# A change to a kernel

A Trainium2 kernel in raw Bass. Each change is traced through the code before it is run; then its result is given, and at the end why.

## The inputs

From the reference program:

~~~python
kernel_name = 'mk_conv_seq_d4_conv_nchw64_578b1a'
~~~

The reference program's inputs, by name, type and shape:

~~~text
x: float32 [4, 64, 64, 64]
L0_conv_dwh_w: float32 [64, 1, 3, 1]
L0_conv_dwh_b: float32 [64]
L0_conv_dww_w: float32 [64, 1, 1, 3]
L0_conv_dww_b: float32 [64]
L0_conv_conv_w: float32 [64, 64, 1, 1]
L0_conv_conv_b: float32 [64]
L0_conv_bn_g: float32 [64]
L0_conv_bn_b: float32 [64]
L0_conv_bn_m: float32 [64]
L0_conv_bn_v: float32 [64]
L0_conv_ln_g: float32 [64]
L0_conv_ln_b: float32 [64]
L0_conv_in_proj_w: float32 [256, 64]
L0_conv_convd_w: float32 [128, 1, 4]
L0_conv_convd_b: float32 [128]
L0_conv_x_proj_w: float32 [36, 128]
L0_conv_dt_proj_w: float32 [128, 4]
L0_conv_dt_proj_b: float32 [128]
L0_conv_A_log: float32 [128, 16]
L0_conv_Dp: float32 [128]
L0_conv_out_proj_w: float32 [64, 128]
L1_conv_hd_w: float32 [96, 64]
L1_conv_hm_in_w: float32 [384, 96]
L1_conv_hm_conv_w: float32 [192, 1, 4]
L1_conv_hm_conv_b: float32 [192]
L1_conv_hm_xproj_w: float32 [198, 192]
L1_conv_hm_dproj_w: float32 [192, 6]
L1_conv_hm_dproj_b: float32 [192]
L1_conv_hm_A_log: float32 [192, 96]
L1_conv_hm_D: float32 [192]
L1_conv_hm_out_w: float32 [96, 192]
L1_conv_hu_w: float32 [64, 96]
L1_conv_hn_gamma: float32 [64]
L1_conv_hn_beta: float32 [64]
L1_conv_hn_mean: float32 [64]
L1_conv_hn_var: float32 [64]
L1_conv_wd_w: float32 [96, 64]
L1_conv_wm_in_w: float32 [384, 96]
L1_conv_wm_conv_w: float32 [192, 1, 4]
L1_conv_wm_conv_b: float32 [192]
L1_conv_wm_xproj_w: float32 [198, 192]
L1_conv_wm_dproj_w: float32 [192, 6]
L1_conv_wm_dproj_b: float32 [192]
L1_conv_wm_A_log: float32 [192, 96]
L1_conv_wm_D: float32 [192]
L1_conv_wm_out_w: float32 [96, 192]
L1_conv_wu_w: float32 [64, 96]
L1_conv_wn_gamma: float32 [64]
L1_conv_wn_beta: float32 [64]
L1_conv_wn_mean: float32 [64]
L1_conv_wn_var: float32 [64]
L2_conv_w1: float32 [32, 64, 3, 3]
L2_conv_b1: float32 [32]
L2_conv_w2: float32 [9, 32, 1, 1]
L2_conv_b2: float32 [9]
L3_conv_in_proj_w: float32 [256, 64]
L3_conv_conv_w: float32 [128, 4]
L3_conv_conv_b: float32 [128]
L3_conv_x_proj_w: float32 [36, 128]
L3_conv_dt_proj_w: float32 [128, 4]
L3_conv_dt_proj_b: float32 [128]
L3_conv_A_log: float32 [128, 16]
L3_conv_D: float32 [128]
L3_conv_out_proj_w: float32 [64, 128]
L3_conv_proj_w: float32 [64, 64]
L3_conv_proj_b: float32 [64]
L3_conv_ln_g: float32 [64]
L3_conv_ln_b: float32 [64]
~~~

## The kernel

This version passes the check below. Parts that the changes do not touch are left out, as marked.

~~~python
from contextlib import ExitStack
import numpy as np
import concourse.bass as bass
from concourse import mybir
F32 = mybir.dt.float32
BF16 = mybir.dt.bfloat16
ALU = mybir.AluOpType
ACT = mybir.ActivationFunctionType
AX_X = mybir.AxisListType.X
B, C, H, W = 4, 64, 64, 64
L = H * W
NT = B * L
TOK = 512
ROWS = TOK // W
TPB = L // TOK
TILES = NT // TOK
HT = TILES // 2
HIST = 3
SLOT = HIST + TOK
PADR = 2 * H + 3
PADW = W + 2
D = 128
NS = 16
RANK = 4
DX = 192
NX = 96
RX = 6
EX = 96
JB = DX // 64
G16 = NX // 16
SEQ = 64
NSEQ = TOK // SEQ
RESET = 1.0e5
HALF_LOG = 0.5 * float(np.log(1.0e6))
def image_row(b2, rb):
    return b2 * (H + 1) + rb * ROWS
def phase_conv_norm(nc, sem, ident_in, w, x, seq_s, hn_s):
    with ExitStack() as ctx:
        def sb(name, shape):
            return ctx.enter_context(nc.sbuf_tensor("a_" + name, shape, F32))
        def ps(name, shape):
            return ctx.enter_context(nc.psum_tensor("a_" + name, shape, F32))
# ... lines 43 to 62 left out
        pc = ps("pc", [128, TOK])
        pm = ps("pm", [128, TOK])
        pv = ps("pv", [128, TOK])
        pb = ps("pb", [128, 512])
        DWH_B, DWW_B, CONV_B, BN_G, BN_B, BN_M, BN_V, LN_G, LN_B, TH, TW = 0, 1, 2, 3, 4, 5, 6, 7, 8, 9, 12
# ... lines 68 to 73 left out
        PREP = 12
        with nc.Block() as block:
            @block.sync
            def _(sp):
# ... lines 78 to 90 left out
                with sp.Fori(0, 2) as b2:
                    with sp.Fori(0, TPB) as rb:
# ... lines 93 to 99 left out
                        for g in range(2):
                            sp.dma_start(hn_s[:, bass.ds(b2 * TPB + rb + g * HT, 1), HIST:SLOT],
                                         hn[g * C:(g + 1) * C, :].unsqueeze(1)).then_inc(s_out, 16)
                        for g in range(2):
                            sp.dma_start(hn_s[:, bass.ds(b2 * TPB + rb + g * HT + 1, 1), 0:HIST],
                                         hn[g * C:(g + 1) * C, TOK - HIST:TOK].unsqueeze(1)).then_inc(s_out, 16)
                sp.wait_ge(s_out, 16 * (B + 6 * HT))
                for t in range(0, TILES, TPB):
# ... lines 108 to 112 left out
                def step(ins):
                    k[0] += 1
                    ins.then_inc(s_dve, 1)
                    dve.wait_ge(s_dve, k[0])
# ... lines 117 to 155 left out
            def _(act):
# ... lines 157 to 163 left out
                with act.Fori(0, HT) as i:
                    act.wait_ge(s_conv, i + 1)
                    act.wait_ge(s_out, i * 96 + 16 * B)
                    a.activation(seq[:], pc[:], ACT.Relu, bias=shift[:], scale=scale[:]).then_inc(s_seq, 1)
                    act.wait_ge(s_mean, i + 1)
                    a.activation(sq[:], pm[:], ACT.Square).then_inc(s_sq, 1)
# ... lines 170 to 174 left out
            def _(pe):
                t = nc.tensor
                pe.wait_ge(s_dve, 7)
                t.matmul(pb[:, 0:1], plain[:], sumb[:], start=True, stop=True).then_inc(s_bias, 1)
                pe.wait_ge(s_img, 16 * B)
                with pe.Fori(0, 2) as b2:
# ... lines 181 to 192 left out
def phase_mamba(nc, sem, ident_in, tag, w, u_s, res_s, out_s, reset, final):
    with ExitStack() as ctx:
        def sb(name, shape, dtype=F32):
            return ctx.enter_context(nc.sbuf_tensor(tag + name, shape, dtype))
        def ps(name, shape):
            return ctx.enter_context(nc.psum_tensor(tag + name, shape, F32))
        GV, LAG = 8, 4
        UB = 4
# ... lines 201 to 203 left out
        CB, DTB, DP, AL = 0, 1, 2, 3
# ... lines 205 to 238 left out
        dx = sb("dx", [D, 2, TOK])
        av = sb("av", [D, UB, TOK])
        bv = sb("bv", [D, UB, TOK])
# ... lines 242 to 252 left out
        pb = ps("pb", [128, 2, TOK])
        pc = ps("pc", [128, 2, TOK])
        py = ps("py", [128, 2, TOK])
# ... lines 256 to 263 left out
        s_bb, s_cb, s_a, s_c = (sem(tag + n) for n in ("b_bcast", "c_bcast", "decay", "c_copied"))
        s_b, s_h, s_g, s_y = (sem(tag + n) for n in ("dbx", "states", "c_times_h", "y_added"))
        s_st, s_yz, s_o = (sem(tag + n) for n in ("state_kept", "gated", "out_proj"))
        s_sq, s_var, s_rs, s_pn, s_tn = (sem(tag + n) for n in ("squares", "var", "rstd", "normed", "silu_tanh"))
        NW = 10 + (3 if final else 0)
        def tiles(eng):
            yield 0, 0, False, True
            with eng.Fori(0, TILES // 2 - 1) as m:
                for k in (1, 2):
                    yield m * 2 + k, k % 2, True, True
            yield TILES - 1, 1, True, False
        with nc.Block() as block:
# ... lines 276 to 287 left out
                def load_input(i, p):
                    sync.dma_start(u[0:C, p:p + 1, :], u_s[:, bass.ds(i, 1), :]).then_inc(s_u[p], 16)
                    sync.dma_start(u[C:128, p:p + 1, 0:SLOT - 1], u_s[:, bass.ds(i, 1), 1:SLOT]).then_inc(s_u[p], 16)
                def load_residual(i, p):
                    sync.dma_start(res[:, p, :], res_s[:, bass.ds(i * TOK, TOK)]).then_inc(s_res[p], 16)
                def store(i):
                    sync.dma_start(out_s[:, bass.ds(i * TOK, TOK)], ot[:]).then_inc(s_out, 16)
# ... lines 295 to 310 left out
            def _(dve):
                v = nc.vector
                k = [0]
                def step(ins):
                    k[0] += 1
                    ins.then_inc(s_prep, 1)
                    dve.wait_ge(s_prep, k[0])
# ... lines 318 to 350 left out
                def silu(T):
                    dve.wait_ge(s_tanh, 2 * T + 1)
                    v.tensor_scalar(v0[:], pf[:], cbh[:, 0:1], None, ALU.add).then_inc(s_v, 1)
                    dve.wait_ge(s_v, T + 1)
                    v.scalar_tensor_tensor(xc[:], th[:], 1.0, v0[:], ALU.add, ALU.mult).then_inc(s_xc, 1)
                def gates(T, tp):
                    dve.wait_ge(s_tanh, 2 * T + 2)
                    v.scalar_tensor_tensor(gate[:, tp], tg[:], 1.0, pg[:], ALU.add, ALU.mult).then_inc(s_gate, 1)
                def remainder(T, tp):
                    dve.wait_ge(s_hi, T + 1)
                    v.tensor_tensor(rest[:], pf[:], bc[:, tp], ALU.subtract).then_inc(s_rest, 1)
                def low(T, tp):
                    dve.wait_ge(s_mid, T + 1)
                    v.tensor_tensor(bc[32:64, tp], rest[32:64], bc[32:64, tp], ALU.subtract).then_inc(s_bc, 1)
                def steps(T, tp):
                    dve.wait_ge(s_sp, T + 1)
                    v.tensor_tensor(dt[:, tp], dt[:, tp], sp[:], ALU.add).then_inc(s_dt, 1)
                    dve.wait_ge(s_dt, T + 1)
                    v.tensor_tensor(dx[:, tp], dt[:, tp], xc[:], ALU.mult).then_inc(s_dx, 1)
                def gated(T, tp):
                    dve.wait_ge(s_y, (T + 1) * NS + GV)
                    v.tensor_tensor(yz[:], py[:, tp], gate[:, tp], ALU.mult).then_inc(s_yz, 1)
                def residual_ready(T, tp):
                    dve.wait_ge(s_res[tp], T * 8 + (16 if tp == 0 else 8))
                def out_plain(T, tp):
                    dve.wait_ge(s_o, T + 1)
                    dve.wait_ge(s_out, 16 * T + 16)
                    residual_ready(T, tp)
                    v.tensor_tensor(ot[:], py[0:C, tp], res[:, tp], ALU.add).then_inc(s_done, 1)
                def norm(T):
                    dve.wait_ge(s_rs, T + 1)
                    v.tensor_tensor(n3[:], n1[:], n2[:], ALU.mult).then_inc(s_pn, 1)
                    dve.wait_ge(s_pn, 3 * T + 1)
                    v.tensor_scalar(n1[:], n3[:], half[:, 1:2], half[:, 2:3], ALU.mult, ALU.add).then_inc(s_pn, 1)
                def out_silu(T, tp):
                    dve.wait_ge(s_tn, T + 1)
                    v.scalar_tensor_tensor(n3[:], n2[:], 1.0, n1[:], ALU.add, ALU.mult).then_inc(s_pn, 1)
                    dve.wait_ge(s_pn, 3 * T + 3)
                    dve.wait_ge(s_out, 16 * T + 16)
                    residual_ready(T, tp)
                    v.tensor_tensor(ot[:], n3[:], res[:, tp], ALU.add).then_inc(s_done, 1)
                def product(i, p, n):
                    un = i * NS + n
                    dve.wait_ge(s_bb, un + 1)
                    dve.wait_ge(s_h, un + 1)
                    v.tensor_tensor(bv[:, n % UB, :], pb[:, n % 2, :], dx[:, p], ALU.mult).then_inc(s_b, 1)
                def scan(i, n):
                    un = i * NS + n
                    dve.wait_ge(s_b, un + 3)
                    dve.wait_ge(s_a, un + 1)
                    v.tensor_tensor_scan(hs[:, n, :], av[:, n % UB, :], bv[:, n % UB, :], st[:, n:n + 1],
                                         ALU.mult, ALU.add).then_inc(s_h, 1)
                silu(0)
                gates(0, 0)
# ... lines 405 to 407 left out
                for i, p, before, behind in tiles(dve):
# ... lines 409 to 429 left out
                    scan(i, NS - 1)
                    dve.wait_ge(s_h, i * NS + NS + UB)
                    v.tensor_scalar(st[:], hs[:, :, TOK - 1], keep[:, bass.ds(i, 1)], None, ALU.mult).then_inc(s_st, 1)
                    dve.wait_ge(s_st, i + 1)
# ... lines 434 to 442 left out
            def _(act):
# ... lines 444 to 447 left out
                def tanhs(T):
                    act.wait_ge(s_xz, T + 1)
                    a.activation(th[:], pf[:], ACT.Tanh, bias=cbh[:, 0:1]).then_inc(s_tanh, 1)
                    a.activation(tg[:], pg[:], ACT.Tanh).then_inc(s_tanh, 1)
                def high(T, tp):
                    act.wait_ge(s_rows, T + 1)
                    a.activation(bc[:, tp], pf[:], ACT.Copy).then_inc(s_hi, 1)
                def softplus(T, tp):
                    act.wait_ge(s_dtp, T + 1)
                    a.activation(sp[:], pg[:], ACT.Abs, bias=cols[:, DTB:DTB + 1]).then_inc(s_act, 1)
                    a.activation(dt[:, tp], pg[:], ACT.Relu, bias=cols[:, DTB:DTB + 1])
                    act.wait_ge(s_act, 2 * T + 1)
                    a.activation(sp[:], sp[:], ACT.Exp, scale=-1.0).then_inc(s_act, 1)
                def middle(T, tp):
                    act.wait_ge(s_rest, T + 1)
                    a.activation(bc[0:64, tp], rest[0:64], ACT.Copy).then_inc(s_mid, 1)
                def log(T):
                    act.wait_ge(s_act, 2 * T + 2)
                    a.activation(sp[:], sp[:], ACT.Ln, bias=1.0).then_inc(s_sp, 1)
                def squares(T, tp):
                    act.wait_ge(s_o, T + 1)
                    a.activation(n1[:], py[0:C, tp], ACT.Identity, bias=half[:, 0:1])
                    a.activation(n2[:], py[0:C, tp], ACT.Square, bias=half[:, 0:1]).then_inc(s_sq, 1)
                def rsqrt(T, tp):
                    act.wait_ge(s_var, T + 1)
                    a.activation(n2[:], py[0:C, tp], ACT.Ln, bias=eps[0:C, :]).then_inc(s_sq, 1)
                    act.wait_ge(s_sq, 2 * T + 2)
                    a.activation(n2[:], n2[:], ACT.Exp, scale=-0.5).then_inc(s_rs, 1)
                def tanh_out(T):
                    act.wait_ge(s_pn, 3 * T + 2)
                    a.activation(n2[:], n1[:], ACT.Tanh).then_inc(s_tn, 1)
# ... lines 479 to 483 left out
                for i, p, before, behind in tiles(act):
                    act.wait_ge(s_dt, i + 1)
                    for n in range(NS):
                        un = i * NS + n
                        act.wait_ge(s_h, un + 1)
                        a.activation(av[:, n % UB, :], dt[:, p], ACT.Exp, scale=amat[:, n:n + 1]).then_inc(s_a, 1)
                        act.wait_ge(s_cb, un + 1)
                        act.wait_ge(s_g, un + 1)
                        a.activation(cv[:, n % UB, :], pc[:, n % 2, :], ACT.Copy).then_inc(s_c, 1)
                        if before and n == 6 and final:
                            squares(i - 1, 1 - p)
# ... lines 495 to 512 left out
            @block.gpsimd
            def _(pool):
                g = nc.gpsimd
                for i, p, before, behind in tiles(pool):
                    for n in range(NS):
                        un = i * NS + n
                        pool.wait_ge(s_h, un + 1 + UB)
                        pool.wait_ge(s_c, un + 3)
                        pool.wait_ge(s_y, un + 1)
                        g.tensor_tensor(gv[:, n % GV, :], hs[:, n, :], cv[:, n % UB, :], ALU.mult).then_inc(s_g, 1)
            @block.tensor
            def _(pe):
# ... lines 525 to 527 left out
                if final:
# ... lines 529 to 531 left out
                    pe.wait_ge(s_wps, 4)
                    t.matmul(pb[:, 0, 0:C], opw[:], pjc[:], start=True, stop=True).then_inc(s_wps, 1)
                pe.wait_ge(s_ready, 1)
                def in_proj(T, tp, first):
                    pe.wait_ge(s_u[tp], T * 16 + (32 if tp == 0 else 16))
                    if not first:
                        pe.wait_ge(s_rest, T)
                    for m in range(2):
                        t.matmul(pf[:], tapw[:, m, :], u[:, tp, 2 * m:2 * m + TOK], start=(m == 0), stop=(m == 1))
                def gate_proj(T, tp, first):
                    if not first:
                        pe.wait_ge(s_act, 2 * T)
                    t.matmul(pg[:], gatew[:], u[0:C, tp, HIST:SLOT], start=True, stop=True).then_inc(s_xz, 1)
                def x_proj(T):
                    pe.wait_ge(s_xc, T + 1)
                    t.matmul(pf[:], wbc[:].rearrange("p a n -> p (a n)"), xc[:], start=True, stop=True).then_inc(s_rows, 1)
                def dt_proj(T):
                    pe.wait_ge(s_gate, T + 1)
                    t.matmul(pg[:], wdt[:], xc[:], start=True, stop=True).then_inc(s_dtp, 1)
                def out_proj(T, tp):
                    pe.wait_ge(s_yz, T + 1)
                    t.matmul(py[0:C, tp], outT[:], yz[:], start=True, stop=True).then_inc(s_o, 1)
                def variance(T, tp):
                    pe.wait_ge(s_sq, 2 * T + 1)
                    t.matmul(py[:, tp], mean[:], n2[:], start=True, stop=True).then_inc(s_var, 1)
                def add(i, p, n):
                    pe.wait_ge(s_g, i * NS + n + 1 + UB)
                    t.matmul(py[:, p], ident[:], gv[:, n % GV, :], start=False, stop=(n == NS - 1),
                             skip_group_check=True).then_inc(s_y, 1)
# ... lines 561 to 564 left out
                for i, p, before, behind in tiles(pe):
                    pe.wait_ge(s_bc, i + 1)
                    for n in range(NS):
                        un = i * NS + n
                        pe.wait_ge(s_b, un + 1)
                        t.matmul(pb[:, n % 2, :], sel[:, n, :], bc[:, p], start=True, stop=True).then_inc(s_bb, 1)
                        pe.wait_ge(s_c, un + 1)
                        t.matmul(pc[:, n % 2, :], sel[:, NS + n, :], bc[:, p], start=True, stop=True).then_inc(s_cb, 1)
                        if n >= LAG:
                            add(i, p, n - LAG)
# ... lines 575 to 595 left out
def phase_axis(nc, sem, ident_in, tag, w, x_s, acc, vertical):
    with ExitStack() as ctx:
        def sb(name, shape, dtype=F32):
            return ctx.enter_context(nc.sbuf_tensor(tag + name, shape, dtype))
        def ps(name, shape):
            return ctx.enter_context(nc.psum_tensor(tag + name, shape, F32))
        JT = JB * TOK
# ... lines 603 to 610 left out
        TAP, CB, DTB, DP = 0, 4, 5, 6
# ... lines 612 to 627 left out
        dx = sb("dx", [128, 2, JB, TOK])
# ... lines 629 to 632 left out
        av = sb("av", [128, 2, JT])
        bv = sb("bv", [128, 4, JT])
        rv = sb("rv", [128, 4, JT])
        pf = ps("pf", [128, TOK])
        pb = ps("pb", [128, 2, TOK])
        pc = ps("pc", [128, 2, TOK])
        py = ps("py", [128, JB, TOK])
# ... lines 640 to 646 left out
        s_bb, s_cb, s_a, s_t = (sem(tag + n) for n in ("b_bcast", "c_bcast", "decay", "ratio_tanh"))
        s_b, s_rc, s_h, s_g, s_y = (sem(tag + n) for n in ("dbx", "ratio_c", "states", "product", "y_added"))
        s_yz, s_o, s_ac, s_done = (sem(tag + n) for n in ("gated", "out", "consts", "tile_done"))
        BC_FILLS = [[(0, g) for g in range(4)], [(1, g) for g in range(4)], [(0, 4), (1, 4), (0, 5), (1, 5)]]
        F_X, F_DT, F_BC = 0, JB, 2 * JB
        F_Z = F_BC + len(BC_FILLS)
        FRONT = F_O = F_Z + JB
        NF = FRONT + 1
        AT = HT
        LAG = 2
        def tiles(eng):
            with eng.Fori(0, 2) as b2:
                with eng.Fori(0, AT // 4) as rb:
                    for p in range(2):
                        yield b2, rb, p, b2 * (AT // 2) + rb * 2 + p
# ... lines 662 to 670 left out
        NW = 1 + 2 + 1 + 2 + 1 + 2 + 1 + 2 * (1 + 1 + 1 + 1)
        with nc.Block() as block:
            @block.sync
            def _(sp):
                def ld(dst, src):
                    sp.dma_start(dst, src).then_inc(s_w, 16)
# ... lines 677 to 689 left out
                def stack_pieces(T):
                    for m, fill in enumerate(BC_FILLS):
                        sp.wait_ge(s_low, 3 * T + m + 1)
                        if m == 2:
                            sp.wait_ge(s_rc, T * NX + 2)
                        for k, (kind, g) in enumerate(fill):
                            for a in range(3):
                                sp.dma_start(bc[32 * a:32 * a + 32, kind * G16 + g, :],
                                             pieces[32 * k:32 * k + 32, m, a, :]).then_inc(s_bc[m // 2], 16)
# ... lines 699 to 721 left out
            def _(dve):
                v = nc.vector
                k = [0]
                def step(ins):
                    k[0] += 1
                    ins.then_inc(s_prep, 1)
                    dve.wait_ge(s_prep, k[0])
# ... lines 729 to 774 left out
                def conv(T, base, first, j):
                    if j > 0 or not first:
                        dve.wait_ge(s_xc, T * JB + j)
                    dve.wait_ge(s_fe, base + F_X + j + 2)
                    for n in range(4):
                        src = xpad[:, :, n:n + SEQ]
                        tap = cols[:, j, TAP + n:TAP + n + 1]
                        if n == 0:
                            ins = v.tensor_scalar(seqs(cvb[:]), src, tap, cols[:, j, CB:CB + 1], ALU.mult, ALU.add)
                        else:
                            dve.wait_ge(s_cv, (T * JB + j) * 3 + n)
                            ins = v.scalar_tensor_tensor(seqs(cvb[:]), src, tap, seqs(cvb[:]), ALU.mult, ALU.add)
                        ins.then_inc(s_cv if n < 3 else s_v, 1)
                def silu(T, j):
                    dve.wait_ge(s_v, T * JB + j + 1)
                    dve.wait_ge(s_th, T * JB + j + 1)
                    v.scalar_tensor_tensor(xc[:, j, :], th[:], 1.0, cvb[:], ALU.add, ALU.mult).then_inc(s_xc, 1)
                def gates(T, tp, j):
                    dve.wait_ge(s_tz, T * JB + j + 1)
                    v.scalar_tensor_tensor(gate[:, tp, j, :], tz[:], 1.0, pf[:], ALU.add, ALU.mult).then_inc(s_fe, 1)
                def steps(T, tp):
                    dtt, sf = dt[:, tp], sfx[:, tp]
                    dve.wait_ge(s_sp, T + 1)
                    v.tensor_tensor(dtt, dtt, sf, ALU.add).then_inc(s_dt, 1)
                    dve.wait_ge(s_dt, T + 1)
                    v.tensor_tensor(dx[:, tp], dtt, xc[:], ALU.mult)
                    for j in range(JB):
                        last = v.tensor_tensor_scan(sf[:, j, :], mask[:], dtt[:, j, :], 0.0, ALU.mult, ALU.add)
                    last.then_inc(s_pf, 1)
                    dve.wait_ge(s_pf, 3 * T + 1)
                    v.memset(dtt.rearrange("p j (s l) -> p j s l", l=SEQ)[:, :, :, 0], RESET)
                    s4 = sf.rearrange("p j (s l) -> p j s l", l=SEQ)
                    v.tensor_copy(tot[:], s4[:, :, :, SEQ - 1]).then_inc(s_pf, 1)
                    dve.wait_ge(s_pf, 3 * T + 2)
                    for j in range(JB):
                        last = v.tensor_tensor(s4[:, j], s4[:, j], tot[:, j, :].unsqueeze(2).broadcast_to([128, NSEQ, SEQ]),
                                               ALU.subtract)
                    last.then_inc(s_pf, 1)
                    dve.wait_ge(s_pf, 3 * T + 3)
                    v.memset(mark[:, 8:9], 0.0).then_inc(s_rdy, 1)
                def remainder(T, base, m):
                    if m > 0:
                        dve.wait_ge(s_low, 3 * T + m)
                    dve.wait_ge(s_hi, 3 * T + m + 1)
                    v.tensor_tensor(rest[:], pf[:], pieces[:, m, 0, :], ALU.subtract).then_inc(s_fe, 1)
                def low(T, m):
                    dve.wait_ge(s_mid, 3 * T + m + 1)
                    v.tensor_tensor(pieces[:, m, 2, :], rest[:], pieces[:, m, 1, :], ALU.subtract).then_inc(s_low, 1)
                def unit(i, p, q, n):
                    un = i * NX + q * 16 + n
                    b3 = bv[:, n % 4, :].rearrange("p (j t) -> p j t", j=JB)
                    r3 = rv[:, n % 4, :].rearrange("p (j t) -> p j t", j=JB)
                    dve.wait_ge(s_bb, un + 1)
                    dve.wait_ge(s_g, un + 1)
                    v.tensor_tensor(b3, dx[:, p], pb[:, n % 2, :].unsqueeze(1).broadcast_to([128, JB, TOK]),
                                    ALU.mult).then_inc(s_b, 1)
                    dve.wait_ge(s_t, un + 1)
                    dve.wait_ge(s_cb, un + 1)
                    v.scalar_tensor_tensor(r3, r3, 1.0, pc[:, n % 2, :].unsqueeze(1).broadcast_to([128, JB, TOK]),
                                           ALU.add, ALU.mult).then_inc(s_rc, 1)
                    dve.wait_ge(s_a, un + 1)
                    dve.wait_ge(s_b, un + 3)
                    v.tensor_tensor_scan(bv[:, n % 4, :], av[:, n % 2, :], bv[:, n % 4, :], 0.0,
                                         ALU.mult, ALU.add).then_inc(s_h, 1)
                for j in range(JB):
                    conv(0, 0, True, j)
                    silu(0, j)
                steps(0, 0)
                for m in range(3):
                    remainder(0, 0, m)
                    low(0, m)
                for j in range(JB):
                    gates(0, 0, j)
                for b2, rb, p, i in tiles(dve):
                    for n in range(16):
                        unit(i, p, 0, n)
                        for j in range(JB):
                            if n == 6 + 2 * j:
                                silu(i + 1, j)
                            if n == 4 + 2 * j:
                                conv(i + 1, FRONT + NF * i, False, j)
                    steps(i + 1, 1 - p)
                    with dve.Fori(1, G16 - 1) as q:
                        for n in range(16):
                            unit(i, p, q, n)
                    for n in range(16):
                        unit(i, p, G16 - 1, n)
                        for m in range(3):
                            if n == 1 + 3 * m:
                                remainder(i + 1, FRONT + NF * i, m)
                            if n == 3 + 3 * m:
                                low(i + 1, m)
                        for j in range(JB):
                            if n == 10 + 2 * j:
                                gates(i + 1, 1 - p, j)
                    dve.wait_ge(s_y, (i + 1) * NX + 4)
                    v.tensor_tensor(gate[:, p], gate[:, p], py[:], ALU.mult).then_inc(s_yz, 1)
                    dve.wait_ge(s_o, i + 1)
                    v.memset(mark[:, 10:11], 0.0).then_inc(s_fe, 1)
                    if vertical:
                        v.memset(mark[:, 9:10], 0.0).then_inc(s_done, 1)
                    else:
                        v.tensor_tensor(tz[:], tz[:], xt[:, p, :], ALU.add).then_inc(s_ac, 1)
                        dve.wait_ge(s_ac, i + 1)
                        image = acc[:, bass.ds(1 + b2 * (H + 1) + (rb * 2 + p) * ROWS, ROWS), 1:1 + W]
                        v.tensor_tensor(image, image, tz[:].rearrange("p (r c) -> p r c", c=W),
                                        ALU.add).then_inc(s_done, 1)
            @block.scalar
            def _(act):
                a = nc.scalar
                act.wait_ge(s_prep, 1)
                act.wait_ge(s_w, 16 * NW)
                a.activation(bsc[:, 3:4], bn[:, 3:4], ACT.Ln, bias=consts[:, 1:2]).then_inc(s_act, 1)
                act.wait_ge(s_act, 1)
                a.activation(bsc[:, 3:4], bsc[:, 3:4], ACT.Exp, scale=-0.5).then_inc(s_aexp, 1)
                act.wait_ge(s_aexp, 2)
                a.activation(amat[:], amat[:], ACT.Exp).then_inc(s_aexp, 1)
                act.wait_ge(s_done, 2)
                def copy(T, base, first, j):
                    act.wait_ge(s_ff, base + F_X + j + 1)
                    if j > 0 or not first:
                        act.wait_ge(s_v, T * JB + j)
                    a.activation(xpad[:, :, HIST:HIST + SEQ], pf[:].rearrange("p (s l) -> p s l", l=SEQ),
                                 ACT.Copy).then_inc(s_fe, 1)
                def tanh_x(T, first, j):
                    if j > 0 or not first:
                        act.wait_ge(s_xc, T * JB + j)
                    act.wait_ge(s_v, T * JB + j + 1)
                    a.activation(th[:], cvb[:], ACT.Tanh).then_inc(s_th, 1)
                def tanh_z(T, base, j):
                    act.wait_ge(s_ff, base + F_Z + j + 1)
                    act.wait_ge(s_done, T + 1)
                    a.activation(tz[:], pf[:], ACT.Tanh).then_inc(s_tz, 1)
                def softplus(T, base, tp, j):
                    act.wait_ge(s_ff, base + F_DT + j + 1)
                    a.activation(sfx[:, tp, j, :], pf[:], ACT.Abs, bias=cols[:, j, DTB:DTB + 1]).then_inc(s_act, 1)
                    a.activation(dt[:, tp, j, :], pf[:], ACT.Relu, bias=cols[:, j, DTB:DTB + 1]).then_inc(s_fe, 1)
                    act.wait_ge(s_act, 2 * JB * T + 2 * j + 2)
                    a.activation(sfx[:, tp, j, :], sfx[:, tp, j, :], ACT.Exp, scale=-1.0).then_inc(s_act, 1)
                def log(T, tp):
                    act.wait_ge(s_act, 2 * JB * T + 2 * JB + 1)
                    a.activation(sfx[:, tp], sfx[:, tp], ACT.Ln, bias=1.0).then_inc(s_sp, 1)
                def high(T, base, m):
                    act.wait_ge(s_ff, base + F_BC + m + 1)
                    a.activation(pieces[:, m, 0, :], pf[:], ACT.Copy).then_inc(s_hi, 1)
                def middle(T, base, m):
                    act.wait_ge(s_fe, base + F_BC + m + 2)
                    a.activation(pieces[:, m, 1, :], rest[:], ACT.Copy).then_inc(s_mid, 1)
                def unit(i, p, q, n):
                    un = i * NX + q * 16 + n
                    at = q * 16 + n
                    act.wait_ge(s_y, un + 1)
                    for j in range(JB):
                        ins = a.activation(rv[:, n % 4, j * TOK:(j + 1) * TOK], sfx[:, p, j, :], ACT.Tanh,
                                           bias=consts[:, 0:1], scale=amh[:, j, bass.ds(at, 1)])
                    ins.then_inc(s_t, 1)
                    act.wait_ge(s_h, un + 1)
                    for j in range(JB):
                        ins = a.activation(av[:, n % 2, j * TOK:(j + 1) * TOK], dt[:, p, j, :], ACT.Exp,
                                           scale=amat[:, j, bass.ds(at, 1)])
                    ins.then_inc(s_a, 1)
                for j in range(JB):
                    copy(0, 0, True, j)
                    tanh_x(0, True, j)
                for j in range(JB):
                    softplus(0, 0, 0, j)
                log(0, 0)
                for m in range(3):
                    high(0, 0, m)
                    middle(0, 0, m)
                for j in range(JB):
                    tanh_z(0, 0, j)
                for b2, rb, p, i in tiles(act):
                    base = FRONT + NF * i
                    act.wait_ge(s_rdy, i + 1)
                    for n in range(16):
                        unit(i, p, 0, n)
                        for j in range(JB):
                            if n == 5 + 2 * j:
                                tanh_x(i + 1, False, j)
                            if n == 4 + 2 * j:
                                copy(i + 1, base, False, j)
                            if n == 12 + j:
                                softplus(i + 1, base, 1 - p, j)
                    log(i + 1, 1 - p)
                    with act.Fori(1, G16 - 1) as q:
                        for n in range(16):
                            unit(i, p, q, n)
                    for n in range(16):
                        unit(i, p, G16 - 1, n)
                        for m in range(3):
                            if n == 1 + 3 * m:
                                high(i + 1, base, m)
                            if n == 3 + 3 * m:
                                middle(i + 1, base, m)
                        for j in range(JB):
                            if n == 10 + 2 * j:
                                tanh_z(i + 1, base, j)
                    act.wait_ge(s_ff, base + NF)
                    if vertical:
                        rows = acc[:, bass.ds(1 + b2 * (H + 1), H), bass.ds(1 + (rb * 2 + p) * NSEQ, NSEQ)]
                        a.activation(rows.rearrange("p h w -> p w h"), pf[:].rearrange("p (w h) -> p w h", h=H),
                                     ACT.Identity, bias=bsc[:, 1:2], scale=bsc[:, 0:1]).then_inc(s_o, 1)
                    else:
                        a.activation(tz[:], pf[:], ACT.Identity, bias=bsc[:, 1:2], scale=bsc[:, 0:1]).then_inc(s_o, 1)
            @block.gpsimd
            def _(pool):
                for b2, rb, p, i in tiles(pool):
                    with pool.Fori(0, G16) as q:
                        for n in range(16):
                            un = i * NX + q * 16 + n
                            pool.wait_ge(s_rc, un + 3)
                            pool.wait_ge(s_h, un + 3)
                            nc.gpsimd.tensor_tensor(rv[:, n % 4, :], rv[:, n % 4, :], bv[:, n % 4, :],
                                                    ALU.mult).then_inc(s_g, 1)
            @block.tensor
            def _(pe):
                t = nc.tensor
                pe.wait_ge(s_w, 16 * NW)
                t.matmul(pf[:, 0:2 * DX], down2, inT, start=True, stop=True).then_inc(s_wps, 1)
                for kk in range(JB):
                    t.matmul(py[:, kk, 0:DX], xpr2[:, kk].rearrange("r g d -> r (g d)"), dtT, start=True,
                             stop=True).then_inc(s_wps, 1)
                for j in range(JB):
                    t.matmul(pb[:, j % 2, (j // 2) * 64:(j // 2) * 64 + 64], outw2[:, j].rearrange("e g d -> e (g d)"),
                             upT, start=True, stop=True).then_inc(s_wps, 1)
                def front_free(base, f):
                    pe.wait_ge(s_fe, base + f + 1)
                def in_proj(base, tp, j):
                    front_free(base, F_X + j if j < JB else F_Z + j - JB)
                    xin = xt[:, tp, :]
                    if vertical:
                        xin = xin.rearrange("p (h w) -> p w h", w=NSEQ)
                    t.matmul(pf[:].rearrange("p (a b) -> p a b", b=SEQ) if vertical else pf[:], inw[:, j, :], xin,
                             start=True, stop=True).then_inc(s_ff, 1)
                def dt_proj(T, base, j):
                    if j == 0:
                        pe.wait_ge(s_xc, T * JB + JB)
                    front_free(base, F_DT + j)
                    for kk in range(JB):
                        mm = t.matmul(pf[:], wdt[:, kk, j, :], xc[:, kk, :], start=(kk == 0), stop=(kk == JB - 1))
                    mm.then_inc(s_ff, 1)
                def bc_proj(base, m):
                    front_free(base, F_BC + m)
                    for kk in range(JB):
                        mm = t.matmul(pf[:], wbc[:, kk, 4 * m:4 * m + 4].rearrange("p s g n -> p (s g n)"),
                                      xc[:, kk, :], start=(kk == 0), stop=(kk == JB - 1))
                    mm.then_inc(s_ff, 1)
                def spread(i, q, n):
                    un = i * NX + q * 16 + n
                    lhsT = sel[:, n % 16].rearrange("p g d -> p (g d)")
                    pe.wait_ge(s_b, un + 1)
                    t.matmul(pb[:, n % 2, :], lhsT, bc[:, bass.ds(q + n // 16, 1), :].squeeze(1),
                             start=True, stop=True).then_inc(s_bb, 1)
                    pe.wait_ge(s_rc, un + 1)
                    t.matmul(pc[:, n % 2, :], lhsT, bc[:, bass.ds(q + (G16 + n // 16), 1), :].squeeze(1),
                             start=True, stop=True).then_inc(s_cb, 1)
                def add(i, q, n):
                    pe.wait_ge(s_g, i * NX + q * 16 + n + 5)
                    for j in range(JB):
                        mm = t.matmul(py[:, j, :], ident[:], rv[:, n % 4, j * TOK:(j + 1) * TOK], start=False,
                                      stop=True, skip_group_check=True)
                    mm.then_inc(s_y, 1)
                def open_tile(i):
                    for j in range(JB):
                        t.matmul(py[:, j, :], diag_d[:, j, :], xc[:, j, :], start=True, stop=False, skip_group_check=True)
# ... lines 1041 to 1053 left out
                for b2, rb, p, i in tiles(pe):
# ... lines 1055 to 1058 left out
                        spread(i, 0, n + 1)
                        if n >= LAG:
                            add(i, 0, n - LAG)
                        for j in range(JB):
                            if n == 3 and j == 0:
                                pe.wait_ge(s_x[1 - p], 32 * (b2 * (AT // 4) + rb) + 32 * (p + 1))
                            if n == 3 + 2 * j:
                                in_proj(base, 1 - p, j)
                            if n == 11 + j:
                                dt_proj(i + 1, base, j)
                    with pe.Fori(1, G16 - 1) as q:
                        for n in range(16):
                            spread(i, q, n + 1)
                            add(i, q, n - LAG)
                    for n in range(16):
                        if n < 15:
                            spread(i, G16 - 1, n + 1)
                        add(i, G16 - 1, n - LAG)
                        for j in range(JB):
                            if n == 9 + 2 * j:
                                in_proj(base, 1 - p, JB + j)
                            if n == 3 * j:
                                bc_proj(base, j)
                    for n in range(16 - LAG, 16):
                        add(i, G16 - 1, n)
                    pe.wait_ge(s_yz, i + 1)
                    front_free(base, F_O)
                    for j in range(JB):
                        mm = t.matmul(pf[:], wo[:, j, :], gate[:, p, j, :], start=(j == 0), stop=(j == JB - 1))
                    mm.then_inc(s_ff, 1)
                    pe.wait_ge(s_bc[0], 16 * 24 * (i + 2))
                    spread(i + 1, 0, 0)
                    open_tile(i + 1)
def phase_filter(nc, sem, ident_in, w, acc, x_s, slots_s):
    with ExitStack() as ctx:
        def sb(name, shape):
            return ctx.enter_context(nc.sbuf_tensor("f_" + name, shape, F32))
        def ps(name, shape):
            return ctx.enter_context(nc.psum_tensor("f_" + name, shape, F32))
        MID, K9, BLK = C // 2, 9, TOK // 128
        ident = sb("ident", [128, 128])
        w1T = sb("w1T", [128, K9, MID])
        w1 = sb("w1", [128, K9, 2, MID])
# ... lines 1102 to 1122 left out
        s_h, s_h1, s_h2, s_l, s_d = sem("f_conv1"), sem("f_biased"), sem("f_leaky"), sem("f_logits"), sem("f_dve_step")
        s_lx, s_ex, s_p, s_t, s_wt = sem("f_shifted"), sem("f_exp"), sem("f_softmax"), sem("f_transposed"), sem("f_weights_t")
        s_wb, s_pr, s_sum = sem("f_weight_bcast"), sem("f_product"), sem("f_summed")
        NW = 1 + 2 * 3 + 1
        OUTS = 6
        with nc.Block() as block:
            @block.sync
            def _(sp):
# ... lines 1131 to 1136 left out
                with sp.Fori(0, 2) as b2:
                    with sp.Fori(0, TPB) as rb:
                        i = b2 * TPB + rb
                        sp.wait_ge(s_done, i + 2)
                        for g in range(2):
                            q = slice(g * C, (g + 1) * C)
                            t = b2 * TPB + rb + g * HT
                            sp.dma_start(x_s[:, bass.ds(t * TOK, TOK)], ot[q, :]).then_inc(s_out, 16)
                            sp.dma_start(slots_s[:, bass.ds(t, 1), HIST:SLOT], ot[q, :].unsqueeze(1)).then_inc(s_out, 16)
                            sp.dma_start(slots_s[:, bass.ds(t + 1, 1), 0:HIST],
                                         ot[q, TOK - HIST:TOK].unsqueeze(1)).then_inc(s_out, 16)
                sp.dma_start(slots_s[:, 0, 0:HIST], zero[:]).then_inc(s_out, 16)
                sp.wait_ge(s_out, 16 * OUTS * (HT + 1) + 16)
            @block.vector
            def _(dve):
                v = nc.vector
                k = [0]
                def step(ins):
                    k[0] += 1
                    ins.then_inc(s_prep, 1)
                    dve.wait_ge(s_prep, k[0])
# ... lines 1158 to 1169 left out
                STEPS = 4
                with dve.Fori(0, 2) as b2:
                    with dve.Fori(0, TPB) as rb:
# ... lines 1173 to 1177 left out
                        v.tensor_tensor(lg[:], pl[:, 0:BLK * 2 * K9].rearrange("p (m n) -> p m n", n=K9),
                                        b2r[:].unsqueeze(1).broadcast_to([128, BLK * 2, K9]), ALU.add).then_inc(s_d, 1)
                        dve.wait_ge(s_d, i * STEPS + 1)
                        v.tensor_reduce(mx[:], lg[:], AX_X, ALU.max).then_inc(s_d, 1)
# ... lines 1182 to 1214 left out
            def _(act):
                a = nc.scalar
                act.wait_ge(s_w, 16 * NW)
                with act.Fori(0, HT) as i:
                    act.wait_ge(s_h, i + 1)
                    a.activation(h1[:], ph[0:2 * MID, :], ACT.Identity, bias=b1[:]).then_inc(s_h1, 1)
                    act.wait_ge(s_lx, i + 1)
                    a.activation(ex[:], lg[:], ACT.Exp).then_inc(s_ex, 1)
                    act.wait_ge(s_t, i + 1)
                    a.activation(wt[:], pt[0:2 * K9, :], ACT.Copy).then_inc(s_wt, 1)
            @block.tensor
            def _(pe):
                t = nc.tensor
                def conv(i, r):
                    if not isinstance(i, int) or i > 0:
                        pe.wait_ge(s_h1, i)
                    for n in range(K9):
                        mm = t.matmul(ph[0:2 * MID, :], w1[:, n].rearrange("p g m -> p (g m)"),
                                      acc[:, bass.ds(r + n // 3, ROWS), n % 3:n % 3 + W],
                                      start=(n == 0), stop=(n == K9 - 1))
                    mm.then_inc(s_h, 1)
                def weights(i, next_row):
                    pe.wait_ge(s_h2, i + 1)
# ... lines 1238 to 1244 left out
                    for m in range(BLK):
                        mm = t.matmul(pt[0:2 * K9, m * 128:(m + 1) * 128],
                                      lg[:, 2 * m:2 * m + 2, :].rearrange("p g n -> p (g n)"), ident[:],
                                      start=True, stop=True)
                    mm.then_inc(s_t, 1)
                    pe.wait_ge(s_wt, i + 1)
                    for n in range(K9):
# ... lines 1252 to 1261 left out
def phase_clear(nc, sem, acc):
    s_clear = sem("acc_cleared")
    with nc.Block() as block:
        @block.vector
        def _(dve):
            nc.vector.memset(acc[:], 0.0).then_inc(s_clear, 1)
            dve.wait_ge(s_clear, 1)
def build(nc, ins, out):
    seq_s = nc.dram_tensor("seq_s", [C, NT], F32).ap()
    hn_s = nc.dram_tensor("hn_s", [C, TILES + 1, SLOT], F32).ap()
    first_s = nc.dram_tensor("first_s", [C, NT], F32).ap()
    filt_s = nc.dram_tensor("filt_s", [C, NT], F32).ap()
    slots_s = nc.dram_tensor("slots_s", [C, TILES + 1, SLOT], F32).ap()
    ident = ins["ident"]
    def part(prefix):
        return {k[len(prefix):]: v for k, v in ins.items() if k.startswith(prefix)}
    def run(phase, *args, **kw):
        with nc.cleanup_on_exit():
            phase(nc, lambda name: nc.alloc_semaphore(name=name), *args, **kw)
    run(phase_conv_norm, ident, ins, ins["x"], seq_s, hn_s)
    run(phase_mamba, ident, "m0_", part("M0_"), hn_s, seq_s, first_s, reset=True, final=False)
    with nc.sbuf_tensor("acc", [128, PADR, PADW], F32) as acc:
# ... lines 1284 to 1290 left out
    def cc(*xs):
        return np.ascontiguousarray(np.concatenate([x.reshape(x.shape[0], -1) for x in xs], axis=1))
# ... lines 1293 to 1298 left out
    def mamba(tag, p, taps, convb, dp):
        out[tag + "inT"] = t(a[p + "in_proj_w"].T)
        out[tag + "cols"] = cc(a[p + convb], a[p + "dt_proj_b"], a[p + dp], a[p + "A_log"])
        out[tag + "xpT"] = t(a[p + "x_proj_w"].T)
        out[tag + "xpr"] = t(a[p + "x_proj_w"][0:RANK])
        out[tag + "dtT"] = t(a[p + "dt_proj_w"].T)
        out[tag + "outT"] = t(a[p + "out_proj_w"].T)
        out[tag + "taps"] = t(a[p + taps].reshape(D, 4).T)
# ... lines 1307 to 1330 left out
def kernel(**inputs):
# ... lines 1332 to 1335 left out
    for name, a in layouts(inputs).items():
        arrays[f"in_{name}"] = a
        ins[name] = nc.dram_tensor(f"in_{name}", a.shape, mybir.dt.from_np(a.dtype), kind="ExternalInput").ap()
    out = nc.dram_tensor("out_0", (C, NT), F32, kind="ExternalOutput").ap()
# ... lines 1340 to 1344 left out
~~~

## The check

Each version is built for the chip and then run in the instruction-level simulator with its race detector on. The run must end, and the outputs must be finite and agree with the reference within bounds. A version can fail by a data race, a semaphore race, a deadlock, NaN or inf, wrong values, a read of memory that it has not written, or a refusal by the build. The simulator fills memory that was never written with NaN and refuses most reads of bytes that still belong to an earlier tile.

## Change 1, to the kernel above

~~~diff
--- before.py
+++ after.py
@@ -820,22 +820,27 @@
                 def low(T, m):
                     dve.wait_ge(s_mid, 3 * T + m + 1)
                     v.tensor_tensor(pieces[:, m, 2, :], rest[:], pieces[:, m, 1, :], ALU.subtract).then_inc(s_low, 1)
-                def unit(i, p, q, n):
+                def pair(i, p, q, n):
                     un = i * NX + q * 16 + n
-                    b3 = bv[:, n % 4, :].rearrange("p (j t) -> p j t", j=JB)
-                    r3 = rv[:, n % 4, :].rearrange("p (j t) -> p j t", j=JB)
-                    dve.wait_ge(s_bb, un + 1)
-                    dve.wait_ge(s_g, un + 1)
-                    v.tensor_tensor(b3, dx[:, p], pb[:, n % 2, :].unsqueeze(1).broadcast_to([128, JB, TOK]),
-                                    ALU.mult).then_inc(s_b, 1)
-                    dve.wait_ge(s_t, un + 1)
-                    dve.wait_ge(s_cb, un + 1)
-                    v.scalar_tensor_tensor(r3, r3, 1.0, pc[:, n % 2, :].unsqueeze(1).broadcast_to([128, JB, TOK]),
-                                           ALU.add, ALU.mult).then_inc(s_rc, 1)
-                    dve.wait_ge(s_a, un + 1)
-                    dve.wait_ge(s_b, un + 3)
-                    v.tensor_tensor_scan(bv[:, n % 4, :], av[:, n % 2, :], bv[:, n % 4, :], 0.0,
-                                         ALU.mult, ALU.add).then_inc(s_h, 1)
+                    for m in range(2):
+                        k4 = (n + m) % 4
+                        dve.wait_ge(s_bb, un + m + 1)
+                        dve.wait_ge(s_g, un + m + 1)
+                        v.tensor_tensor(bv[:, k4, :].rearrange("p (j t) -> p j t", j=JB), dx[:, p],
+                                        pb[:, m, :].unsqueeze(1).broadcast_to([128, JB, TOK]),
+                                        ALU.mult).then_inc(s_b, 1)
+                    for m in range(2):
+                        r3 = rv[:, (n + m) % 4, :].rearrange("p (j t) -> p j t", j=JB)
+                        dve.wait_ge(s_t, un + m + 1)
+                        dve.wait_ge(s_cb, un + m + 1)
+                        v.scalar_tensor_tensor(r3, r3, 1.0, pc[:, m, :].unsqueeze(1).broadcast_to([128, JB, TOK]),
+                                               ALU.add, ALU.mult).then_inc(s_rc, 1)
+                    for m in range(2):
+                        k4 = (n + m) % 4
+                        dve.wait_ge(s_a, un + m + 1)
+                        dve.wait_ge(s_b, un + m + 3)
+                        v.tensor_tensor_scan(bv[:, k4, :], av[:, m, :], bv[:, k4, :], 0.0,
+                                             ALU.mult, ALU.add).then_inc(s_h, 1)
                 for j in range(JB):
                     conv(0, 0, True, j)
                     silu(0, j)
@@ -846,8 +851,8 @@
                 for j in range(JB):
                     gates(0, 0, j)
                 for b2, rb, p, i in tiles(dve):
-                    for n in range(16):
-                        unit(i, p, 0, n)
+                    for n in range(0, 16, 2):
+                        pair(i, p, 0, n)
                         for j in range(JB):
                             if n == 6 + 2 * j:
                                 silu(i + 1, j)
@@ -855,14 +860,14 @@
                                 conv(i + 1, FRONT + NF * i, False, j)
                     steps(i + 1, 1 - p)
                     with dve.Fori(1, G16 - 1) as q:
-                        for n in range(16):
-                            unit(i, p, q, n)
-                    for n in range(16):
-                        unit(i, p, G16 - 1, n)
+                        for n in range(0, 16, 2):
+                            pair(i, p, q, n)
+                    for n in range(0, 16, 2):
+                        pair(i, p, G16 - 1, n)
                         for m in range(3):
-                            if n == 1 + 3 * m:
+                            if n == 2 + 4 * m:
                                 remainder(i + 1, FRONT + NF * i, m)
-                            if n == 3 + 3 * m:
+                            if n == 4 + 4 * m:
                                 low(i + 1, m)
                         for j in range(JB):
                             if n == 10 + 2 * j:
@@ -950,7 +955,7 @@
                     for n in range(16):
                         unit(i, p, 0, n)
                         for j in range(JB):
-                            if n == 5 + 2 * j:
+                            if n == 7 + 2 * j:
                                 tanh_x(i + 1, False, j)
                             if n == 4 + 2 * j:
                                 copy(i + 1, base, False, j)
@@ -963,9 +968,9 @@
                     for n in range(16):
                         unit(i, p, G16 - 1, n)
                         for m in range(3):
-                            if n == 1 + 3 * m:
+                            if n == 1 + 4 * m:
                                 high(i + 1, base, m)
-                            if n == 3 + 3 * m:
+                            if n == 4 + 4 * m:
                                 middle(i + 1, base, m)
                         for j in range(JB):
                             if n == 10 + 2 * j:
@@ -984,7 +989,7 @@
                         for n in range(16):
                             un = i * NX + q * 16 + n
                             pool.wait_ge(s_rc, un + 3)
-                            pool.wait_ge(s_h, un + 3)
+                            pool.wait_ge(s_h, un + (4 if n % 2 == 0 else 3))
                             nc.gpsimd.tensor_tensor(rv[:, n % 4, :], rv[:, n % 4, :], bv[:, n % 4, :],
                                                     ALU.mult).then_inc(s_g, 1)
             @block.tensor
@@ -1077,7 +1082,7 @@
                         for j in range(JB):
                             if n == 9 + 2 * j:
                                 in_proj(base, 1 - p, JB + j)
-                            if n == 3 * j:
+                            if n == 4 * j:
                                 bc_proj(base, j)
                     for n in range(16 - LAG, 16):
                         add(i, G16 - 1, n)
~~~

### Trace

1. Hunks in order.
 - DVE `unit` becomes `pair`: two products, two ratio ops, two scans. It touches `bv`, `rv`, `av`, `dx`, `pb`, `pc` and `s_bb, s_g, s_b, s_t, s_cb, s_rc, s_a, s_h`.
 - The DVE first block steps n by 2, with silu at 6, 8, 10 and conv at 4, 6, 8 unchanged.
 - The DVE middle loop and last block step by 2. In the last block `remainder` is at n = 2, 6, 10 (was 1, 4, 7), `low` at 4, 8, 12 (was 3, 6, 9), and gates stay at 10, 12, 14.
 - ACT `tanh_x` is at 7, 9, 11 (was 5, 7, 9).
 - ACT `high` is at 1, 5, 9 and `middle` at 4, 8, 12. `tanh_z` stays at 10, 12, 14.
 - Pool waits `s_h` at un+4 for even n.
 - PE `bc_proj` is at 0, 4, 8 (was 0, 3, 6). The z `in_proj` stays at 9, 11, 13.

2. Starting counts. The old unit waited `s_b, un + 3` after its own product, so `s_b` starts at 2 and reads un+3 once product un is done. Pool's un+3 waits give `s_rc` and `s_h` the same start of 2. `add` waits `s_g` at un+5, so `s_g` starts at 4. The end wait `(i + 1) * NX + 4` gives `s_y` a start of 4. The prep lines that do this are left out, but the printed waits agree.

3. Does the second product of a pair get its inputs? Take un even. Product un+1 needs `s_bb` at un+2, which is `spread(un+1)` in PE trip un. That spread waits `s_b` at un+2 (product un-1) and then `s_rc` at un+2 (ratio un-1), both in the previous pair. Before it PE ran `add(un-3)`, whose pool step is odd and needs scan un-3. That closes.
 `spread(un+2)` rewrites `pb` bank 0 only after `s_b` = un+3, which is product un, so the bank is not read and written together. `pc` follows the same way through `s_rc`.

4. ACT inside a pair. Unit un+1 waits `s_y` at un+2 (add un-3) and `s_h` at un+2 (scan un-1). Both come before the pair. `av[:, m, :]` is free by then and `s_a` un+2 is reachable. `bv` slot (un+1)%4 is guarded by `s_g` un+2, pool step un-3. The scan's `s_b` un+m+3 covers its own product.

5. Pool's new wait: even un needs scan un+1. No step of that pair waits on pool un, since the latest one needed is un-3. The last trip of a block is n = 15, which is odd and waits un+3. No cycle here.

6. First block interleave. `copy(0)` sits after ACT unit 4 and needs `in_proj(0)` of PE trip 3, which does not need pair 4. Unit 5 follows and pair 4 ends, then conv 0. `copy(1)` after unit 6 waits for conv 0, which comes before pair 6. `tanh_x(0)` after unit 7 waits for conv 0, and silu 0 after pair 6 waits for that tanh. `copy(2)` after unit 8 needs conv 1, issued after pair 6. `tanh_x(1)` at 9 needs silu 0 and conv 1; `tanh_x(2)` at 11 needs silu 1 and conv 2, both after pair 8. silu 2 comes after pair 10.
 `dt_proj(0)` in PE trip 11 needs silu 2. Pair 10 needs only spreads 10 and 11, issued in trips 9 and 10. Softplus 0, 1, 2 after units 12, 13, 14 use dt_proj of trips 11, 12, 13, all reachable. This block closes, and the move of `tanh_x` is what makes it fit.

7. Last block, first fill. `bc_proj(0)` is in PE trip 0, `high(0)` after unit 1, `remainder(0)` after pair 2, `middle(0)` after unit 4 (before unit 5), and `low(0)` after pair 4. Each wait looks back, so it closes. Second fill: `bc_proj(1)` in trip 4 needs remainder 0; `high(1)` after unit 5; `remainder(1)` after pair 6; `middle(1)` after unit 8; `low(1)` after pair 8. It closes. Third fill: `bc_proj(2)` in trip 8 needs remainder 1; `high(2)` after unit 9; `remainder(2)` after pair(10).

8. Who needs `remainder(2)`? F_X = 0, F_DT = 3, F_BC = 6, F_Z = 9, FRONT = 12, NF = 13. Increments of `s_fe` per tile are 3 copies, 3 softplus, 3 remainders, 3 gates and 1 memset, which makes 13. `middle` waits base+F_BC+m+2, so after remainder m the count is base+8+m. With remainders 0 and 1 done it stands at base+9.
 PE trip 9 calls `in_proj(base, 1 - p, JB + 0)`, hence `front_free(base, F_Z)`, a wait for base+10. That value arrives only with `remainder(2)`. The PE line that sets `base` is left out; ACT's `base = FRONT + NF * i` and the DVE argument `FRONT + NF * i` give the counting.

9. Can `remainder(2)` be reached? It follows `pair(i, p, G16 - 1, 10)` on DVE. That pair's second product waits `s_bb` at un+2 (un for n = 10), which is `spread(11)`. PE issues `spread(i, G16 - 1, n + 1)` for 11 in trip 10, after trip 9's `in_proj`. The in_proj waits for base+10, that for remainder 2, that for product 11, that for spread 11, and that sits behind the in_proj on PE's queue. The cycle is closed.
 Could another increment of `s_fe` fill the gap? The next are the gates, after `remainder(2)` in DVE order, and ACT has no `s_fe` increment in this block. None can.

10. A second cycle crosses ACT. `tanh_z(0)` after unit 10 waits `s_ff` at base+F_Z+1 from that same in_proj, and unit 11 comes behind it, while pair 10 needs `s_t` and `s_a` of unit 11. Before the change remainder 2 stood after unit 7, ahead of trip 9, so the old order had no such loop. Later tiles repeat it, but tile i = 0 already stops.

11. Remaining places: `low(2)` at 12 after `middle(2)` at 12 would be reachable only past the stall. Operand shapes and engines are those of the old ops, with bank index m equal to n % 2 for even n.

12. Weighing. No race, bad operand or wrong value was found before tile 0's last group in the first `phase_axis` run. There PE, DVE and ACT wait on each other on every schedule, because the loop is made of in-order queues and fixed counts. The forecast is a deadlock.

Verdict before the run: it deadlocks (chance of passing: 2 in 100).

### Result

The version deadlocked.

~~~text
DeadlockException: Deadlock detected!
simulate(): machine quiescent with 13 timeline(s) still parked — deadlock:
  Core 0: PE waits for ACT, ACT waits for PE.
  The program has branches, so an instruction said to be still to come may never run.
  Core 0: PE is stuck at I-7179 (Matmult, kernel.py:1013): h_front_free (Sem112) is 21 and must be >= 22. ACT I-4422 (Activation, kernel.py:902) adds 1 on each pass of its loop, and ACT is stuck in that loop at I-5274; 25 more instructions would add to it.
  Core 0: ACT is stuck at I-5274 (RegisterAlu, just before kernel.py:912): h_front_full (Sem111) is 21 and must be >= 22. PE I-6696 (Matmult, kernel.py:1013) adds 1 on each pass of its loop, and PE is stuck in that loop at I-7179; 25 more instructions would add to it.
  Core 0: PL is stuck at I-6440 (RegisterAlu, just before kernel.py:993): h_ratio_c (Sem128) is 92 and must be >= 93. DVE I-2939 (TensorScalarPtr, kernel.py:836) adds 1 on each pass of its loop, and DVE is stuck in that loop at I-3521; 95 more instructions would add to it.
  Core 0: DVE is stuck at I-3521 (EventSemaphore, just before kernel.py:829): h_b_bcast (Sem123) is 91 and must be >= 92. PE I-6651 (Matmult, kernel.py:1032) adds 1 on each pass of its loop, and PE is stuck in that loop at I-7179; 95 more instruct
~~~

## Trying a fix

Step 9 found it: PE's 22 on `h_front_free` is `front_free(base, F_Z)` with `base` 12, still lacking `remainder(2)`; DVE's 92 on `h_b_bcast` is product 11 of pair 10. ACT's 22 on `h_front_full` is step 10's `tanh_z(0)`. The message is cut after that.

~~~diff
--- before.py
+++ after.py
@@ -866,7 +866,7 @@
                         pair(i, p, G16 - 1, n)
                         for m in range(3):
+                            if n == 4 * m:
+                                remainder(i + 1, FRONT + NF * i, m)
                             if n == 2 + 4 * m:
-                                remainder(i + 1, FRONT + NF * i, m)
-                            if n == 4 + 4 * m:
                                 low(i + 1, m)
                         for j in range(JB):
@@ -971,5 +971,5 @@
                             if n == 1 + 4 * m:
                                 high(i + 1, base, m)
-                            if n == 4 + 4 * m:
+                            if n == 2 + 4 * m:
                                 middle(i + 1, base, m)
                         for j in range(JB):
~~~

`remainder` now follows pairs 0, 4, 8; `middle` follows units 2, 6, 10 and `low` pairs 2, 6, 10. Pair 8 needs PE trips only through 8 and ACT units only through 9, so `remainder(2)` precedes trip 9's wait. `tanh_z` and `gates` then close at 10, 12, 14. No count changes. The earlier `low` feeds `stack_pieces` sooner, but fills 0 and 1 touch groups 0 to 3, already read. Tile ends, not yet reached, are the remaining risk. Chance of passing: 90 in 100.

The patched version passed the check.

The run confirms that the cycle is gone and that no second fault shows at the tile ends, which the first run had not reached. The patch cures the fault: `remainder(2)` now comes after pair 8 and before pair 10, so trip 9's wait can be met. The pairs stay; only the later places of `remainder`, `low` and `middle` are given up. Neither hunk was run alone, and the patched version was not run on a chip.

## Why change 1 failed

Each queue issues in order, and a wait is met only by an increment that can still be reached. Before the change, `remainder(2)` followed unit 7, and a unit needed no spread later than its own. A pair also needs the spread of its second unit, which PE issues one trip later.

The Trainium skill's hang page names unsatisfiable waits as a cause of hangs, so a chip would hang too (not run).

The trace in hindsight. The forecast of a deadlock was right. Steps 8 and 9 decided it, and the values in the message bear both out, and also the ACT wait of step 10. The message names ACT's `copy` as what adds to `h_front_free`; the next increment due there is DVE's `remainder(2)`, as step 9 counts.

Step 6 is false in "the move of `tanh_x` is what makes it fit". At the old places 5, 7 and 9, `tanh_x(0)` needs conv 0 after pair 4. `tanh_x(1)` needs silu 0 and conv 1 after pair 6, and `tanh_x(2)` needs silu 1 and conv 2 after pair 8. Units 5, 7 and 9 are issued before those waits, so the old places close as well (not run).

Step 2's starting counts and PE's `base` rested on left-out lines. The 22 on `h_front_free` fits a `base` of 12, and the 92 on `h_ratio_c` fits the start of 2 for `s_rc`; the printed part of the message shows none of step 2's other starts. The patched version passed with all of them unchanged.

To carry over. When units are grouped on one engine, check each interleaved step whose increment another engine waits for. It must still come before any group that needs, directly or through a third engine, work queued behind that wait.
